# A change to a kernel

A Trainium2 kernel in raw Bass. Each change is traced through the code before it is run; then its result is given, and at the end why.

## The kernel

This version passes the check below. Parts that the changes do not touch are left out, as marked.

~~~python
from contextlib import ExitStack
import numpy as np
import concourse.bass as bass
from concourse import mybir
ALU = mybir.AluOpType
ACT = mybir.ActivationFunctionType
AX = mybir.AxisListType
F32 = mybir.dt.float32
BF16 = mybir.dt.bfloat16
I32 = mybir.dt.int32
P = 128
S = 2048
D = 128
HEADS, DK = 16, 8
TILES = S // P
CW = 512
CHUNKS = S // CW
TPC = CW // P
QUADS = HEADS // 4
UNITS = CHUNKS * QUADS
HIDDEN, RANK = 512, 16
HT = HIDDEN // P
DI, NST, DTR, CONV = 256, 16, 64, 4
HALVES = DI // P
LR, DDIM, UDIM = 4, 100, 50
EPS = 1e-5
MASKED = -1.0e30
LOWEST = -3.0e38
ROUND = 6
SPLIT_Q = (0, 0, 1, 1, 0, 2)
SPLIT_K = (0, 1, 0, 1, 2, 0)
ROWS = ROUND * DK
HALF = 64
NORMS = 8
H_BOUND = 19.99
CPG = P // NST
GROUPS = DI // CPG
PAIRS = GROUPS // 2
SUBS = 32 // CPG
def build(nc, a):
    ctx = ExitStack()
    with ctx:
        def sb(name, shape, dt=F32):
            return ctx.enter_context(nc.sbuf_tensor(name, shape, dt))
        def sem(name):
            return ctx.enter_context(nc.semaphore(name))
        banks = ctx.enter_context(nc.psum_tensor("bank", [P, 8, CW], F32))
        bank = [banks[:, i, :] for i in range(8)]
        st_bank = bank[0:3]
        pv_ps = bank[7]
        def slot_banks(k):
            return banks[:, 3 + 2 * (k % 2):5 + 2 * (k % 2), :]
# ... lines 53 to 64 left out
        qs = arena_q[:, 0:4096].bitcast(BF16).rearrange("p (b h t) -> p b h t", b=2, h=8)
        ks = arena_k[:, :].bitcast(BF16).rearrange("p (h t) -> p h t", h=8)
        vaug = arena_v[:, :].rearrange("p (j h e) -> p j h e", j=TILES, h=HEADS)
        parts = sb("parts", [P, 2, 2, 3, CW], BF16)
        probs = sb("probs", [P, 3, 4, CW])
# ... lines 70 to 85 left out
        NB, NH, NHC = 2, 2, 4
# ... lines 87 to 91 left out
        c_rep = sb("c_rep", [P, S])
        dtl = flat[0:DTR, S + 4 * CW:S + 8 * CW].bitcast(F32).rearrange("p (a t) -> p a t", a=2)
        sp_a, sp_b = ring[:, 0:2, :], ring[:, 2:4, :]
        carry = sb("carry", [P, GROUPS])
        relu = probs[:, 0, :, :]
        relu2 = probs[:, 1:3, :, :]
        ident = sb("ident", [P, P])
        ident_b = sb("ident_b", [P, P], BF16)
        ones = sb("ones", [P, P])
        mask_kq = sb("mask_kq", [P, P], BF16)
        mask_qk = sb("mask_qk", [P, P], BF16)
        sel = sb("sel", [P, SUBS, P])
        gather = sb("gather", [P, SUBS, 32])
        w_qkvo = sb("w_qkvo", [P, 4, D])
        w_fc = probs[:, 0, 0, :].rearrange("p (m e) -> p m e", m=HT)
        w_pj = probs[:, 0, 1, :]
        fb = sb("fb", [RANK, RANK])
        w_u = sb("w_u", [P, HT, RANK])
        w_v = sb("w_v", [RANK, D])
        gate = sb("gate", [P, 1])
        w_in = probs[:, 0, 2, :].rearrange("p (m e) -> p m e", m=4)
        conv_w = sb("conv_w", [P, HALVES, CONV])
        conv_b = sb("conv_b", [P, HALVES])
        w_x = probs[0:96, 0, 3, 0:DI]
        w_dt = sb("w_dt", [P, HALVES, DTR])
        b_dt = sb("b_dt", [P, HALVES])
        a_log = sb("a_log", [P, HALVES, NST])
        a_rows = sb("a_rows", [GROUPS, P])
        d_par = sb("d_par", [P, HALVES])
        w_out = probs[:, 0, 3, DI:]
        w_l = probs[:, 1, 0, 0:D]
        b_l = sb("b_l", [P, D])
        l_down = sb("l_down", [LR, DDIM])
        l_up = sb("l_up", [UDIM, LR])
        d_aux = probs[0:DDIM, 1, 0, D:2 * D]
        u_aux = probs[:, 1, 0, 2 * D:2 * D + UDIM]
        tern_fc = attn[:, 0, :, :]
        tern_pj = attn[:, 1, :, :].rearrange("p i e -> p (i e)")
# ... lines 130 to 164 left out
        def q_bank(c, m):
            return bank[(1 if c % 2 == 0 else 4) + m]
        def prep_bank(n):
            return bank[6 + n % 2]
# ... lines 169 to 171 left out
        def decay_bank(m):
            return bank[2 + m % 4]
        def group_of(m):
            c, r = divmod(m, GROUPS)
            hf, r = divmod(r, GROUPS // HALVES)
            return c, hf, r % 4, r // 4
        scratch = nc.dram_tensor("split_parts", (2, 3, P, S), BF16, kind="Internal").ap()
        x_in = [sem(f"x_in{c}") for c in range(CHUNKS)]
        wqkv_in, weights_in = sem("wqkv_in"), sem("weights_in")
        N_WEIGHTS = 22
        PREP_SLOTS = 11
        consts = sem("consts")
# ... lines 184 to 200 left out
        max_rows = [sem(f"max_rows{i}") for i in range(2)]
        sT_ps, exp_done, pv_done, pv_taken = sem("sT_ps"), sem("exp_done"), sem("pv_done"), sem("pv_taken")
        oT_ps, attn_done, attnT_ps, attnT_done = sem("oT_ps"), sem("attn_done"), sem("attnT_ps"), sem("attnT_done")
        wo_ps, sub_done = sem("wo_ps"), sem("sub_done")
# ... lines 205 to 207 left out
        dtl_ps, dtl_done, bc_ps, bc_taken = sem("dtl_ps"), sem("dtl_done"), sem("bc_ps"), sem("bc_taken")
        dt_ps, sp_a_done, sp_exp, sp_ln, delta_done, dxc_done = (sem(n) for n in ("dt_ps", "sp_a_done", "sp_exp", "sp_ln", "delta_done", "dxc_done"))
        bt_ps, diag_done, bm_ps, bnd_b_done, bnd_abs, bnd_exp, bnd_done = (sem(n) for n in ("bt_ps", "diag_done", "bm_ps", "bnd_b_done", "bnd_abs", "bnd_exp", "bnd_done"))
        over_done, over_ps, flag_done = sem("over_done"), sem("over_ps"), sem("flag_done")
        delta_ps, dxc_in, decay_done, bu_done, h_done, hc_done, hc_used = (
            sem(n) for n in ("delta_ps", "dxc_in", "decay_done", "bu_done", "h_done", "hc_done", "hc_used"))
        y_done, yout_ps, fin_ps, stored = (sem(n) for n in ("y_done", "yout_ps", "fin_ps", "stored"))
        clip_done, carry_set, carry_done, y_sum, y_clip = (sem(n) for n in ("clip_done", "carry_set", "carry_done", "y_sum", "y_clip"))
        eps_set = sem("eps_set")
        unit = [(u // QUADS, u % QUADS) for u in range(UNITS)]
        pieces = [[(i, m, g) for g in range(c + 1) for i in range(TPC) for m in range(2)] for c, _ in unit]
        steps = [TPC * (c + 1) for c, _ in unit]
        piece_base = [sum(len(p) for p in pieces[:u]) for u in range(UNITS + 1)]
        step_base = [sum(steps[:u]) for u in range(UNITS + 1)]
        FIRST = 2
        LEAD = 4
        STEPS = step_base[UNITS]
        PIECE_COST, STEP_COST = 110, 1000
        def queries(c, j):
            return CW - max(0, P * (j - TPC * c))
        def piece_keys(v, p):
            i, _, g = pieces[v][p]
            return CW if g < unit[v][0] else P * (i + 1)
        def deal_pieces():
            order = [(v, p) for v in range(FIRST, UNITS) for p in range(len(pieces[v]))]
            work = [0]
            for v, p in order:
                work.append(work[-1] + 2 * piece_keys(v, p) + PIECE_COST)
            room = [0]
            for c, n in zip([c for c, _ in unit], steps):
                for j in range(n):
                    room.append(room[-1] + queries(c, j) + STEP_COST)
            due = {max(step_base[v] - LEAD, 1): piece_base[v + 1] - piece_base[FIRST] for v in range(FIRST, UNITS)}
            at, done = [], 0
            for s in range(STEPS):
                rate = max([(work[n] - work[done]) / (room[t] - room[s]) for t, n in due.items() if t > s] + [0])
                upto = done
                while upto < len(order) and (work[upto + 1] + work[upto]) / 2 - work[done] < rate * (room[s + 1] - room[s]):
                    upto += 1
                upto = max([upto] + [n for t, n in due.items() if t == s + 1])
                at.append(order[done:upto])
                done = upto
            return at
        pieces_at = deal_pieces()
        turn_at = [[FIRST - 1]] + [[v for v in range(FIRST, UNITS) if (v, len(pieces[v]) - 1) in pieces_at[s - 1]]
                                   for s in range(1, STEPS)]
        def halves(s):
            todo = pieces_at[s]
            n = (len(todo) + 1 - s % 2) // 2
            return todo[:n], todo[n:]
# ... lines 258 to 271 left out
        def job_banks(kind, n):
            return slot_banks(job_at[kind, n])
        LAG = 3
        step_unit = [(u, j) for u in range(UNITS) for j in range(steps[u])]
        weigh_at = [[] for _ in range(2 * STEPS + LAG + 2)]
        for s_, (u, j) in enumerate(step_unit):
            weigh_at[2 * s_ + LAG + (j == 0)].append((u, j, 0))
            weigh_at[2 * s_ + LAG + 1].append((u, j, 1))
        ROUNDS = CHUNKS + 3
        LAST_PIECE = max(s for s in range(STEPS) if pieces_at[s])
        EARLY = [LAST_PIECE + 5, LAST_PIECE + 9]
        def in_round(k, lag):
            return 0 <= k - lag < CHUNKS
        Y_AT, YOUT_AT, STATS5, RSTD5_AT, NORM5, RSTD6_AT, NORM6 = 2, 3, 4, 5, 6, 7, 8
        XT3_AT, TAKE3_AT, FIN_AT, STATS7, RSTD7_AT, NORM7 = 9, 10, 11, 12, 13, 14
        SUM_LAG = 3
        Q = CHUNKS * PAIRS
        block = ctx.enter_context(nc.Block())
        @block.sync
        def _(sp):
# ... lines 292 to 320 left out
            def stack_q(c):
                for par in range(2):
                    for t in range(ROUND):
                        src = scratch[0, SPLIT_Q[t]].rearrange("(hp par d) t -> par d hp t", par=2, d=DK)[par]
                        row = HALF * par + DK * t
                        sp.dma_start(qs[row:row + DK, c % 2, :, :], src[:, :, CW * c:CW * (c + 1)]).then_inc(stacked[c], 16)
            def stack_k(c):
                for par in range(2):
                    for t in range(ROUND):
                        src = scratch[1, SPLIT_K[t]].rearrange("(hp par d) t -> par d hp t", par=2, d=DK)[par]
                        row = HALF * par + DK * t
                        sp.dma_start(ks[row:row + DK, :, CW * c:CW * (c + 1)],
                                     src[:, :, CW * c:CW * (c + 1)]).then_inc(stacked[c], 16)
            def store_parts(c):
                for m in range(2):
                    sp.wait_ge(parts_done, 2 * c + m + 1)
                    sp.dma_start(scratch[m, :, :, CW * c:CW * (c + 1)].rearrange("s p t -> p s t"),
                                 parts[:, c % 2, m, :, :]).then_inc(parts_stored[c], 16)
# ... lines 339 to 346 left out
            stack_k(1)
            for u, (c, quad) in enumerate(unit):
                if u in (4, 6):
                    store_parts(u // 2)
                    sp.wait_ge(parts_stored[u // 2], 32)
                    stack_k(u // 2)
                for c2 in range(2, CHUNKS):
                    if u in next(t for t in turn_at[step_base[QUADS * (c2 - 1)]:] if t)[:1]:
                        sp.wait_ge(sT_ps, 4 * step_base[QUADS * (c2 - 1)])
                        stack_q(c2)
                sp.wait_ge(maxT_done, u + 1)
                for n in range(4):
                    row = HALF * (n % 2) + ROWS
                    sp.dma_start(qs[row:row + 3, c % 2, 2 * quad + n // 2, :],
                                 maxT[3 * n:3 * n + 3, u % 2, :]).then_inc(max_rows[u % 2], 16)
            outr = a["out"][0].rearrange("(i p) e -> p i e", p=P)
# ... lines 363 to 365 left out
            sp.wait_ge(stored, 16 * CHUNKS)
        @block.gpsimd
        def _(pool):
            def chained(ins, n):
                ins.then_inc(consts, 1)
                pool.wait_ge(consts, n)
            chained(nc.gpsimd.memset(ident[:], 1.0), 1)
            chained(nc.gpsimd.affine_select(out=ident[:], in_=ident[:], compare_op=ALU.is_equal, fill=0.0, base=0,
                                            pattern=[[-1, P]], channel_multiplier=1), 2)
            nc.gpsimd.memset(ones[:], 1.0).then_inc(consts, 1)
            nc.gpsimd.memset(xT[:, 0:4], 0.0).then_inc(consts, 1)
            nc.gpsimd.tensor_copy(ident_b[:], ident[:]).then_inc(consts, 1)
            nc.gpsimd.memset(mask_kq[:], 0.0).then_inc(consts, 1)
            chained(nc.gpsimd.memset(mask_qk[:], 0.0), 7)
            nc.gpsimd.affine_select(out=mask_kq[:], in_=mask_kq[:], compare_op=ALU.is_ge, fill=MASKED, base=0,
                                    pattern=[[1, P]], channel_multiplier=-1).then_inc(consts, 1)
            nc.gpsimd.affine_select(out=mask_qk[:], in_=mask_qk[:], compare_op=ALU.is_ge, fill=MASKED, base=0,
                                    pattern=[[-1, P]], channel_multiplier=1).then_inc(consts, 1)
            nc.gpsimd.memset(vaug[:, :, :, DK:], 1.0).then_inc(consts, 1)
            pool.wait_ge(consts, 10)
            nc.gpsimd.memset(arena_k[32:64, :], two_ones).then_inc(pads, 1)
            pool.wait_ge(pads, 1)
            nc.gpsimd.memset(arena_k[96:P, :], two_ones).then_inc(pads, 1)
            pool.wait_ge(pads, 2)
            chained(nc.gpsimd.memset(sel[:], 0.0), 11)
            for g in range(4):
                chained(nc.gpsimd.affine_select(out=sel[:], in_=sel[:], compare_op=ALU.not_equal, fill=1.0,
                                                base=-32 * g, pattern=[[-CPG, SUBS], [-1, CPG], [0, NST]],
                                                channel_multiplier=1), 12 + g)
            chained(nc.gpsimd.memset(gather[:], 1.0), 16)
            chained(nc.gpsimd.affine_select(out=gather[:], in_=gather[:], compare_op=ALU.is_ge, fill=0.0, base=0,
                                            pattern=[[P, SUBS], [-NST, 32]], channel_multiplier=1), 17)
            chained(nc.gpsimd.affine_select(out=gather[:], in_=gather[:], compare_op=ALU.is_ge, fill=0.0, base=NST - 1,
                                            pattern=[[-P, SUBS], [NST, 32]], channel_multiplier=-1), 18)
            for k in range(ROUNDS):
                if in_round(k, 0):
                    for m in range(HT):
                        pool.wait_ge(relu_done, HT * k + m + 1)
                        if k >= 2:
                            pool.wait_ge(pj_ps, k - 1)
                        nc.gpsimd.tensor_tensor(relu2[:, k % 2, m, :], relu[:, m, :], relu[:, m, :],
                                                ALU.mult).then_inc(relu2_done, 1)
            def clip_input(q):
                b = bu_ring[q % NB]
                pool.wait_ge(bu_done, q + 1)
                nc.gpsimd.tensor_scalar(b, b, 10.0, -10.0, ALU.min, ALU.max).then_inc(clip_done, 1)
            def weigh_states(q):
                t = slice(CW * (q // PAIRS), CW * (q // PAIRS + 1))
                pool.wait_ge(h_done, 2 * (q + 1))
                if q >= NHC:
                    pool.wait_ge(hc_used, 2 * (q - NHC + 1))
                c_of_t = c_rep[:, t].rearrange("p (a t) -> p a t", a=1).to_broadcast([P, 2, CW])
                nc.gpsimd.tensor_tensor(hc_ring[q % NHC], h_ring[q % NH], c_of_t, ALU.mult).then_inc(hc_done, 1)
            pool.wait_ge(bc_taken, 2 * CHUNKS)
            clip_input(0)
            for q in range(Q):
# ... lines 422 to 425 left out
        def _(pe):
            mm, tr = pe.matmul, pe.transpose
            def transposed_chunk(k, c, src, dst):
                for i in range(TPC):
                    ins = tr(dst[:, P * i:P * (i + 1)], src[:, c % 2, i, :], ident[:, :])
                ins.then_inc(xT_ps[k], 1)
            def qkv(c):
# ... lines 433 to 448 left out
                ins.then_inc(qkv_ps, 1)
            pe.wait_ge(consts, 2)
            qkv(0)
            qkv(1)
            def slot(n):
                if n >= 2:
                    pe.wait_ge(prep_act, n - 1)
                return prep_bank(n)
# ... lines 457 to 504 left out
            for m in range(HT):
                mm(b9[:, P * m:P * (m + 1)], tern_fc[:, m, :], ident[:, :], start=(m == 0), stop=False,
                   skip_group_check=True)
                ins = mm(b9[:, P * m:P * (m + 1)], q1[:, :], uT[:, P * m:P * (m + 1)], start=False,
                         stop=(m == HT - 1), skip_group_check=True)
            ins.then_inc(prep_pe, 1)
            b10 = slot(10)
            pe.wait_ge(prep_act, 9)
            mm(b10[:, 0:D], w_l[:, :], ident[:, :], start=True, stop=False)
            mm(b10[:, 0:D], r2[:, :], uaT[:, :], start=False, stop=True).then_inc(prep_pe, 1)
            pe.wait_ge(xT_done[0], CHUNKS)
            pe.wait_ge(parts_done, 2 * CHUNKS)
            pe.wait_ge(v_taken, CHUNKS)
            pe.wait_ge(prep_act, PREP_SLOTS)
            pe.wait_ge(consts, 10)
            pe.wait_ge(pads, 2)
            def slot_free(kind, n):
                k = job_at[kind, n]
                if k >= 2:
                    kind, n = jobs[k - 2]
                    if kind == "piece":
                        pe.wait_ge(scores_max, n + 1)
                    elif kind == "max":
                        pe.wait_ge(maxT_done, n + 1)
                    elif kind == "out":
                        pe.wait_ge(attn_done, n + 1)
                    else:
                        pe.wait_ge(sub_done, n + 1)
            def scores(v, p):
                c, quad = unit[v]
                i, m, g = pieces[v][p]
                gp = piece_base[v] + p
                if p == 0 and quad == 0:
                    pe.wait_ge(stacked[c], 16 * 4 * ROUND)
                slot_free("piece", gp)
                b = job_banks("piece", gp)
                on_diag = g == c
                w = P * (i + 1) if on_diag else CW
                for par in range(2):
                    r = HALF * par
                    ins = mm(b[:, par, 0:w], qs[r:r + ROWS, c % 2, 2 * quad + m, P * i:P * (i + 1)],
                             ks[r:r + ROWS, 2 * quad + m, CW * g:CW * g + w], start=True, stop=not on_diag)
                if on_diag:
                    for par in range(2):
                        ins = mm(b[:, par, w - P:w], ident_b[:, :], mask_qk[:, :], start=False, stop=True)
                ins.then_inc(scores_ps, 1)
            def scores_T(u, j, m):
                c, quad = unit[u]
                q0 = CW - queries(c, j)
                on_diag = j >= TPC * c
                for par in range(2):
                    g = 4 * (step_base[u] + j) + 2 * m + par
                    if g >= 3:
                        pe.wait_ge(exp_done, g - 2)
                    r = HALF * par
                    ins = mm(st_bank[g % 3][:, q0:CW], ks[r:r + ROWS + 3, 2 * quad + m, P * j:P * (j + 1)],
                             qs[r:r + ROWS + 3, c % 2, 2 * quad + m, q0:CW], start=True, stop=not on_diag)
                    if not on_diag:
                        ins.then_inc(sT_ps, 1)
                if on_diag:
                    for par in range(2):
                        g = 4 * (step_base[u] + j) + 2 * m + par
                        mm(st_bank[g % 3][:, q0:q0 + P], ident_b[:, :], mask_kq[:, :], start=False,
                           stop=True).then_inc(sT_ps, 1)
            def weigh(u, j, part):
                c, quad = unit[u]
                s = step_base[u] + j
                q0 = max(0, P * (j - TPC * c))
                cut = q0 + (CW - q0 + 1) // 2
                lo, hi = (q0, cut) if part == 0 else (cut, CW)
                if part == 0:
                    if j == 0 and u:
                        pe.wait_ge(pv_taken, u)
                    pe.wait_ge(exp_done, 4 * (s + 1))
                for n in range(4):
                    ins = mm(pv_ps[32 * n:32 * n + 32, lo:hi], vaug[:, j, 4 * quad + n, :],
                             probs[:, s % 3, n, lo:hi], start=(j == 0 and part == 0),
                             stop=(j == steps[u] - 1 and part == 1), tile_position=(0, 32 * n),
                             skip_group_check=True)
                if part == 1:
                    ins.then_inc(pv_done, 1)
            def turn_max(v):
                pe.wait_ge(max_parts, v + 1)
                slot_free("max", v)
                m16 = job_banks("max", v)[:, 0, :].bitcast(BF16)
                for i in range(TPC):
                    ins = tr(m16[0:12, P * i:P * (i + 1)], maxparts[:, v % 2, i, :, :].rearrange("p n s -> p (n s)"),
                             ident_b[:, :])
                ins.then_inc(maxT_ps, 1)
            def turn_out(u):
                pe.wait_ge(pv_taken, u + 1)
                slot_free("out", u)
                b = job_banks("out", u)
                for i in range(TPC):
                    ins = tr(b[:, 0, P * i:P * (i + 1)], oT[:, u % 2, P * i:P * (i + 1)], ident[:, :])
                ins.then_inc(oT_ps, 1)
            def project_out(c):
                pe.wait_ge(attn_done, QUADS * (c + 1))
                slot_free("project", c)
                b = job_banks("project", c)
                for i in range(TPC):
                    ins = tr(b[:, 0, P * i:P * (i + 1)], attn[:, c % 2, i, :], ident[:, :])
                ins.then_inc(attnT_ps, 1)
                pe.wait_ge(attnT_done, c + 1)
                for i in range(TPC):
                    ins = mm(b[:, 1, P * i:P * (i + 1)], attnT[:, P * i:P * (i + 1)], w_qkvo[:, 3, :],
                             start=(i == 0), stop=(i == TPC - 1), skip_group_check=True)
                ins.then_inc(wo_ps, 1)
# ... lines 613 to 637 left out
            def up(c):
                pe.wait_ge(xn_done[1], c + 1)
                if c >= 3:
                    pe.wait_ge(xT_done[2], c - 2)
                transposed_chunk(1, c, xn, bank[0])
                pe.wait_ge(xT_done[1], c + 1)
                for m in range(HT):
                    if HT * c + m >= 2:
                        pe.wait_ge(relu_done, HT * c + m - 1)
                    mm(bank[1 + m % 2], fcT[:, P * m:P * (m + 1)], xTc[c], start=True, stop=True).then_inc(fc_ps, 1)
            def down(c):
                pe.wait_ge(relu2_done, HT * (c + 1))
                if c:
                    pe.wait_ge(x2_done, c)
                for i in range(TPC):
                    for m in range(HT):
                        ins = mm(bank[3][:, P * i:P * (i + 1)], relu2[:, c % 2, m, P * i:P * (i + 1)], pjT[:, m, :],
                                 start=(i == 0 and m == 0), stop=(m == HT - 1), skip_group_check=True)
                ins.then_inc(pj_ps, 1)
# ... lines 657 to 671 left out
            def mamba_transpose(c):
                pe.wait_ge(xn_done[2], c + 1)
                pe.wait_ge(xT_done[1], min(c + 3, CHUNKS))
                transposed_chunk(2, c, attn, bank[0])
            def x_projection(c):
                pe.wait_ge(silu_done, 4 * c + 3)
                for hf in range(HALVES):
                    ins = mm(bank[6][0:DTR, :], wxT[:, hf, 0:DTR], xc[:, hf, CW * c:CW * (c + 1)],
                             start=(hf == 0), stop=(hf == HALVES - 1))
                ins.then_inc(dtl_ps, 1)
                pe.wait_ge(silu_done, 4 * c + 4)
                for hf in range(HALVES):
                    ins = mm(bank[7], wbT[:, hf, :], xc[:, hf, CW * c:CW * (c + 1)],
                             start=(hf == 0), stop=(hf == HALVES - 1))
                ins.then_inc(bc_ps, 1)
                pe.wait_ge(dtl_done, c + 1)
                for hf in range(HALVES):
                    mm(bank[4 + hf], wdtT[:, P * hf:P * (hf + 1)], dtl[:, c % 2, :], start=True,
                       stop=True).then_inc(dt_ps, 1)
                for i in range(TPC):
                    for hf in range(HALVES):
                        t1 = CW * c + P * i
                        ins = mm(bank[6][:, NST * i:NST * (i + 1)], xc[:, hf, t1:t1 + P], wxT[:, hf, DTR:DTR + NST],
                                 start=(i == 0 and hf == 0), stop=(hf == HALVES - 1), skip_group_check=True)
                ins.then_inc(bt_ps, 1)
                pe.wait_ge(bc_taken, 2 * c + 1)
                for hf in range(HALVES):
                    ins = mm(bank[7], wcT[:, hf, :], xc[:, hf, CW * c:CW * (c + 1)],
                             start=(hf == 0), stop=(hf == HALVES - 1))
                ins.then_inc(bc_ps, 1)
            def spread_bmax(c):
                pe.wait_ge(diag_done, c + 1)
                for i in range(TPC):
                    ins = mm(bank[6][:, P * i:P * (i + 1)], ones[:, :], diag[:, i, :], start=(i == 0),
                             stop=(i == TPC - 1), skip_group_check=True)
                ins.then_inc(bm_ps, 1)
# ... lines 708 to 715 left out
                    spread_bmax(k - 3)
                if in_round(k, 1):
                    down(k - 1)
                if in_round(k, 2):
                    mamba_transpose(k - 2)
                    in_projection(k - 2)
                    x_projection(k - 2)
            pe.wait_ge(over_done, 1)
            mm(bank[5][0:1, 0:1], over[:, :], ones[:, 0:1], start=True, stop=True).then_inc(over_ps, 1)
            pe.wait_ge(consts, 18)
            pe.wait_ge(bc_taken, 2 * CHUNKS)
            pe.wait_ge(bnd_b_done, 2 * CHUNKS)
            pe.wait_ge(flag_done, 1)
            pe.wait_ge(silu_done, 4 * CHUNKS)
            def spread(dst, src, m):
                c, hf, blk, sub = group_of(m)
                rows = slice(32 * blk, 32 * blk + 32)
                return mm(dst, sel[rows, sub, :], src[rows, hf, CW * c:CW * (c + 1)], start=True, stop=True,
                          tile_position=(32 * blk, 0))
            def spread_both(q):
                if q >= 2:
                    pe.wait_ge(h_done, 2 * (q - 1))
                if q + 1 < Q:
                    pe.wait_ge(bu_done, q + 1)
                for i in range(2):
                    spread(decay_bank(2 * q + i), delta, 2 * q + i).then_inc(delta_ps, 1)
                if q + 1 < Q:
                    spread_dxc(q + 1)
            def spread_dxc(q):
                for i in range(2):
                    spread(dxc_ps[:, i, :], dxc, 2 * q + i).then_inc(dxc_in, 1)
            def sum_states(q):
                if q % (PAIRS // HALVES) == 0 and q:
                    pe.wait_ge(y_sum, q // (PAIRS // HALVES))
                pe.wait_ge(hc_done, q + 2)
                for m in range(2 * q, 2 * q + 4):
                    _, _, blk, sub = group_of(m)
                    mm(y_ps[32 * blk:32 * blk + 32, :], gather[:, sub, :], hc_ring[m // 2 % NHC][:, m % 2, :],
                       start=(sub == 0), stop=(sub == SUBS - 1), tile_position=(0, 32 * blk),
                       skip_group_check=True).then_inc(hc_used, 1)
            def out_projection(c):
                pe.wait_ge(y_done, 2 * (c + 1))
                if c:
                    pe.wait_ge(x4_done, c)
                for i in range(TPC):
                    t1 = CW * c + P * i
                    for hf in range(HALVES):
                        ins = mm(tail_ps[:, P * i:P * (i + 1)], sz[:, hf, t1:t1 + P], woutT[:, hf, :],
                                 start=(i == 0 and hf == 0), stop=(hf == HALVES - 1), skip_group_check=True)
                ins.then_inc(yout_ps, 1)
            def last_transpose(c):
                pe.wait_ge(xn_done[3], c + 1)
                pe.wait_ge(x3_done, c + 1)
                transposed_chunk(3, c, xn, tail_ps)
            def last_linear(c):
                pe.wait_ge(xT_done[3], c + 1)
                pe.wait_ge(x3_done, c + 1)
                for i in range(TPC):
                    mm(tail_ps[:, P * i:P * (i + 1)], xTc[c][:, P * i:P * (i + 1)], wlT[:, :],
                       start=(i == 0), stop=False, skip_group_check=True)
                    ins = mm(tail_ps[:, P * i:P * (i + 1)], ones[0:1, :], b_l[0:1, :],
                             start=False, stop=(i == TPC - 1), skip_group_check=True)
                ins.then_inc(fin_ps, 1)
# ... lines 779 to 797 left out
        def _(act):
            f = nc.scalar.activation
            def ln_rstd(k, c):
                t = TILES * k + TPC * c
                act.wait_ge(moments_of[k], c + 1)
                f(lnvar[:, t:t + TPC], moments[:, t:t + TPC, 1], ACT.Ln, bias=eps_col[:, 0:1]).then_inc(lnvar_of[k], 1)
                act.wait_ge(lnvar_of[k], c + 1)
                f(rstd[:, t:t + TPC], lnvar[:, t:t + TPC], ACT.Exp, scale=-0.5).then_inc(rstd_of[k], 1)
            def take_xT(k, c, src):
                act.wait_ge(xT_ps[k], c + 1)
                f(xTc[c], src, ACT.Copy).then_inc(xT_done[k], 1)
# ... lines 809 to 811 left out
                ln_rstd(0, c)
            def take_qkv(c):
                take_xT(0, c, bank[0])
                if c >= 2:
                    act.wait_ge(parts_stored[c - 2], 32)
                for m in range(2):
                    act.wait_ge(qkv_ps, 3 * c + m + 1)
                    f(parts[:, c % 2, m, 0, :], q_bank(c, m), ACT.Copy).then_inc(hi_done, 1)
                act.wait_ge(qkv_ps, 3 * c + 3)
                act.wait_ge(consts, 10)
                f(vaug[:, TPC * c:TPC * (c + 1), :, 0:DK],
                  bank[3].rearrange("p (i h d) -> p i h d", i=TPC, h=HEADS), ACT.Copy).then_inc(v_taken, 1)
            def middle_parts(c):
                for m in range(2):
                    act.wait_ge(resid_done, 2 * c + m + 1)
                    f(parts[:, c % 2, m, 1, :], resid[:, m, :], ACT.Copy).then_inc(mid_done, 1)
            take_qkv(0)
            take_qkv(1)
            middle_parts(0)
            def took(ins):
                ins.then_inc(prep_act, 1)
# ... lines 833 to 874 left out
            def take_max(u):
                act.wait_ge(maxT_ps, u + 1)
                if u >= 2:
                    act.wait_ge(max_rows[u % 2], 64 * (u // 2))
                f(maxT[:, u % 2, :], job_banks("max", u)[:, 0, :].bitcast(BF16)[0:12, 0:CW],
                  ACT.Copy).then_inc(maxT_done, 1)
            def take_out(u):
                act.wait_ge(pv_done, step_base[u + 1])
                if u >= 2:
                    act.wait_ge(oT_ps, u - 1)
                f(oT[:, u % 2, :], pv_ps, ACT.Copy).then_inc(pv_taken, 1)
            def take_projection(c):
                b = job_banks("project", c)
                act.wait_ge(attnT_ps, c + 1)
                if c:
                    act.wait_ge(wo_ps, c)
                f(attnT[:, :], b[:, 0, :], ACT.Copy).then_inc(attnT_done, 1)
                act.wait_ge(wo_ps, c + 1)
                f(sub[:, TPC * c:TPC * (c + 1), :].rearrange("p i e -> p (i e)"), b[:, 1, :],
                  ACT.Copy).then_inc(sub_done, 1)
            for u in range(FIRST - 1):
                take_max(u)
            for u, (c, _) in enumerate(unit):
                for j in range(steps[u]):
                    s_ = step_base[u] + j
                    q0 = max(0, P * (j - TPC * c))
                    for n in range(4):
                        act.wait_ge(sT_ps, 4 * s_ + n + 1)
                        if s_ >= 3:
                            act.wait_ge(pv_done, s_ - 2)
                        f(probs[:, s_ % 3, n, q0:CW], st_bank[(4 * s_ + n) % 3][:, q0:CW],
                          ACT.Exp, scale=DK ** -0.5).then_inc(exp_done, 1)
                        if n == 1 and j == 1 and u:
                            take_out(u - 1)
# ... lines 909 to 975 left out
            def decay(q):
                for m in (2 * q, 2 * q + 1):
                    c, hf, blk, sub = group_of(m)
                    g = GROUPS // HALVES * hf + SUBS * blk + sub
                    act.wait_ge(delta_ps, m + 1)
                    f(decay_bank(m), decay_bank(m), ACT.Exp, scale=neg_ag[:, g:g + 1]).then_inc(decay_done, 1)
            def keep_last(q):
                r = 2 * (q % PAIRS)
                act.wait_ge(h_done, 2 * (q + 1))
                f(carry[:, r:r + 2], h_ring[q % NH][:, :, CW - 1], ACT.Copy).then_inc(carry_done, 1)
# ... lines 986 to 1006 left out
        def _(dve):
            v = nc.vector
            step = [0]
            def chained(ins):
                ins.then_inc(dve_step, 1)
                step[0] += 1
                dve.wait_ge(dve_step, step[0])
            def ln_stats(k, c, tile_of):
                t = TILES * k + TPC * c
                for i in range(TPC):
                    ins = v.bn_stats(stats[:, t % (2 * TILES) + i, :], tile_of(i))
                ins.then_inc(stats_of[k], 1)
                dve.wait_ge(stats_of[k], c + 1)
                for i in range(TPC):
                    ins = v.bn_aggr(moments[:, t + i, :], stats[:, t % (2 * TILES) + i, :])
                ins.then_inc(moments_of[k], 1)
            def normalised(k, c, tile_of, out):
                t = TILES * k + TPC * c
                dve.wait_ge(rstd_of[k], c + 1)
                for i in range(TPC):
                    ins = v.tensor_scalar(out[:, c % 2, i, :], tile_of(i), moments[:, t + i, 0:1],
                                          rstd[:, t + i:t + i + 1], ALU.subtract, ALU.mult)
                return ins
            def x_tile(c):
                return lambda i: x[:, TPC * c + i, :]
            def ps_tile(b):
                return lambda i: b[:, P * i:P * (i + 1)]
            def pre_stats(k, c):
                ln_stats(k, c, x_tile(c))
            def pre_norm(k, j, c):
                if c >= 2:
                    dve.wait_ge(xT_ps[j], c - 1)
                normalised(k, c, x_tile(c), attn if j == 2 else xn).then_inc(xn_done[j], 1)
            def post_norm(k, c, tile_of, done):
                chained(normalised(k, c, tile_of, nrm))
                xs = x[:, TPC * c:TPC * (c + 1), :]
                v.tensor_tensor(xs, xs, nrm[:, c % 2, :, :], ALU.add).then_inc(done, 1)
                dve.wait_ge(done, c + 1)
            v.memset(eps_col[:, :], EPS).then_inc(eps_set, 1)
            def residual(c):
                if c:
                    dve.wait_ge(parts_done, 2 * c)
                for m in range(2):
                    dve.wait_ge(hi_done, 2 * c + m + 1)
                    v.tensor_tensor(resid[:, m, :], q_bank(c, m), parts[:, c % 2, m, 0, :],
                                    ALU.subtract).then_inc(resid_done, 1)
            def low_parts(c):
                for m in range(2):
                    dve.wait_ge(mid_done, 2 * c + m + 1)
                    v.tensor_tensor(parts[:, c % 2, m, 2, :], resid[:, m, :], parts[:, c % 2, m, 1, :],
                                    ALU.subtract).then_inc(parts_done, 1)
# ... lines 1058 to 1079 left out
            def ternary(out, w, col):
                n = w.shape[1]
                chained(v.tensor_scalar(tmp_w[:, 0, 0:n], w, scl[:, 2, col:col + 1], None, ALU.is_gt))
                chained(v.scalar_tensor_tensor(tmp_w[:, 1, 0:n], w, scl[:, 0, col:col + 1], tmp_w[:, 0, 0:n],
                                               ALU.is_lt, ALU.subtract))
                chained(v.scalar_tensor_tensor(tmp_w[:, 0, 0:n], tmp_w[:, 1, 0:n], -1.0, w, ALU.mult, ALU.subtract))
                chained(v.tensor_tensor(tmp_w[:, 1, 0:n], w, tmp_w[:, 0, 0:n], ALU.add))
                return v.tensor_scalar(out, tmp_w[:, 1, 0:n], scl[:, 1, col:col + 1], None, ALU.mult)
# ... lines 1088 to 1097 left out
            chained(v.tensor_scalar(neg_a[:, :, :], neg_a[:, :, :], -1.0, None, ALU.mult))
            v.tensor_reduce(a_max[:, :], neg_a[:, :, :], AX.X, ALU.max).then_inc(prep_dve, 1)
            residual(2)
            low_parts(2)
            residual(3)
            low_parts(3)
            def piece_max(w_, p):
                c, _ = unit[w_]
                i, m, g = pieces[w_][p]
                gp = piece_base[w_] + p
                w = CW if g < c else P * (i + 1)
                dve.wait_ge(scores_ps, gp + 1)
                v.tensor_reduce(maxcol[:, w_ % 2, i, 2 * m:2 * m + 2, g], job_banks("piece", gp)[:, :, 0:w], AX.X,
                                ALU.max).then_inc(scores_max, 1)
            def finish_max(w_):
                b = w_ % 2
                dve.wait_ge(scores_max, piece_base[w_ + 1])
                if w_ >= 2:
                    dve.wait_ge(maxT_ps, w_ - 1)
                chained(v.tensor_reduce(rowmax[:, b, :, :], maxcol[:, b, :, :, 0:unit[w_][0] + 1], AX.X, ALU.max))
                chained(v.tensor_scalar(maxparts[:, b, :, :, 0], rowmax[:, b, :, :], -1.0, None, ALU.mult))
                chained(v.scalar_tensor_tensor(maxres[:, b, :, :], rowmax[:, b, :, :], -1.0, maxparts[:, b, :, :, 0],
                                               ALU.mult, ALU.subtract))
                chained(v.tensor_copy(maxparts[:, b, :, :, 1], maxres[:, b, :, :]))
                v.tensor_tensor(maxparts[:, b, :, :, 2], maxres[:, b, :, :], maxparts[:, b, :, :, 1],
                                ALU.subtract).then_inc(max_parts, 1)
            def take_heads(u):
                c, quad = unit[u]
                o = job_banks("out", u)[:, 0, :].rearrange("p (i n e) -> p i n e", i=TPC, n=4)
                dve.wait_ge(oT_ps, u + 1)
                if c >= 2:
                    dve.wait_ge(attnT_ps, c - 1)
                chained(v.reciprocal(rsum[:, u % 2, :, :], o[:, :, :, DK]))
                v.tensor_tensor(attn[:, c % 2, :, 32 * quad:32 * quad + 32].rearrange("p i (n d) -> p i n d", n=4),
                                o[:, :, :, 0:DK],
                                rsum[:, u % 2, :, :].rearrange("p i (n a) -> p i n a", a=1).to_broadcast([P, TPC, 4, DK]),
                                ALU.mult).then_inc(attn_done, 1)
            def attention_stats(c):
                dve.wait_ge(sub_done, c + 1)
                ln_stats(1, c, lambda i: sub[:, TPC * c + i, :])
            def attention_norm(c):
                post_norm(1, c, lambda i: sub[:, TPC * c + i, :], x1_done)
                pre_stats(2, c)
            dve.wait_ge(consts, 10)
            for u in range(FIRST):
                for p in range(len(pieces[u])):
                    piece_max(u, p)
                finish_max(u)
            for u in range(UNITS):
                for j in range(steps[u]):
                    for w_, p in pieces_at[step_base[u] + j]:
                        piece_max(w_, p)
                        if p == len(pieces[w_]) - 1:
                            finish_max(w_)
                    if j == 2 and u:
                        take_heads(u - 1)
                    if step_base[u] + j == EARLY[0]:
                        for c in range(CHUNKS - 1):
                            attention_stats(c)
                        for c in range(CHUNKS - 1):
                            attention_norm(c)
                    if step_base[u] + j == EARLY[1]:
                        for c in range(2):
                            pre_norm(2, 1, c)
            take_heads(UNITS - 1)
            def largest_b(c):
                dve.wait_ge(bt_ps, c + 1)
                chained(v.tensor_reduce(bmax[:, c, :], bank[6][:, 0:TPC * NST].rearrange("p (i n) -> p i n", i=TPC),
                                        AX.X, ALU.max, apply_absolute_value=True))
                if c:
                    dve.wait_ge(bm_ps, c)
                for i in range(TPC):
                    ins = v.tensor_scalar(diag[:, i, :], ident[:, :], bmax[:, c, i:i + 1], None, ALU.mult)
                ins.then_inc(diag_done, 1)
            def take_dt(c):
                for hf in range(HALVES):
                    dve.wait_ge(dt_ps, 2 * c + hf + 1)
                    v.tensor_scalar(sp_a[:, hf, :], bank[4 + hf], b_dt[:, hf:hf + 1], 20.0, ALU.add,
                                    ALU.min).then_inc(sp_a_done, 1)
            def take_delta(c):
                for hf in range(HALVES):
                    dve.wait_ge(sp_ln, 2 * c + hf + 1)
                    v.tensor_scalar(delta[:, hf, CW * c:CW * (c + 1)], sp_a[:, hf, :], 1e-4, 10.0, ALU.add,
                                    ALU.min).then_inc(delta_done, 1)
                for hf in range(HALVES):
                    t = slice(CW * c, CW * (c + 1))
                    dve.wait_ge(delta_done, 2 * c + hf + 1)
                    v.tensor_tensor(dxc[:, hf, t], delta[:, hf, t], xc[:, hf, t], ALU.mult).then_inc(dxc_done, 1)
            def bound_input(c):
                dve.wait_ge(bm_ps, c + 1)
                for hf in range(HALVES):
                    dve.wait_ge(dxc_done, 2 * c + hf + 1)
                    v.tensor_tensor(bnd_b[:, hf, :], dxc[:, hf, CW * c:CW * (c + 1)], bank[6],
                                    ALU.mult).then_inc(bnd_b_done, 1)
# ... lines 1192 to 1232 left out
            def scan_input(q):
                c = q // PAIRS
                dve.wait_ge(dxc_in, 2 * (q + 1))
                if q >= NB:
                    dve.wait_ge(h_done, 2 * (q - NB + 1))
                b_of_t = b_rep[:, CW * c:CW * (c + 1)].rearrange("p (a t) -> p a t", a=1).to_broadcast([P, 2, CW])
                v.tensor_tensor(bu_ring[q % NB], dxc_ps, b_of_t, ALU.mult).then_inc(bu_done, 1)
            def ready_for_scan(m):
                q = m // 2
                dve.wait_ge(clip_done, q + 1)
                dve.wait_ge(decay_done, m + 1)
                if q >= NH:
                    dve.wait_ge(hc_done, q - NH + 1)
                    dve.wait_ge(carry_done, min(q - NH + 1, Q - PAIRS))
            def start_of(m):
                return carry[:, m % GROUPS:m % GROUPS + 1]
            def finish_y(c, hf):
                t = slice(CW * c, CW * (c + 1))
                n = 2 * c + hf
                dve.wait_ge(hc_used, GROUPS * c + GROUPS // HALVES * (hf + 1))
                v.scalar_tensor_tensor(y_a[:, hf, :], xc[:, hf, t], d_par[:, hf:hf + 1], y_ps,
                                       ALU.mult, ALU.add).then_inc(y_sum, 1)
                dve.wait_ge(y_sum, n + 1)
                v.tensor_scalar(y_b[:, hf, :], y_a[:, hf, :], 50.0, -50.0, ALU.min, ALU.max).then_inc(y_clip, 1)
                dve.wait_ge(y_clip, n + 1)
                v.tensor_tensor(sz[:, hf, t], y_b[:, hf, :], sz[:, hf, t], ALU.mult).then_inc(y_done, 1)
# ... lines 1259 to 1292 left out
            def plain_scan(m):
                v.tensor_tensor_scan(h_ring[m // 2 % NH][:, m % 2, :], decay_bank(m), bu_ring[m // 2 % NB][:, m % 2, :],
                                     start_of(m), ALU.mult, ALU.add).then_inc(h_done, 1)
# ... lines 1296 to 1315 left out
_INS = ['L0_attn_x', 'L0_attn_WQ', 'L0_attn_WK', 'L0_attn_WV', 'L0_attn_WO', 'L0_ffn_fast_b', 'L0_ffn_w_fc',
# ... lines 1317 to 1319 left out
def kernel(**inputs):
# ... lines 1321 to 1325 left out
    for name in _INS:
        arr = np.ascontiguousarray(inputs[name]).reshape(np.shape(inputs[name]) or (1, 1))
        arrays[f"in_{name}"] = arr
        aps[name] = nc.dram_tensor(f"in_{name}", arr.shape, mybir.dt.from_np(arr.dtype), kind="ExternalInput").ap()
    aps["out"] = nc.dram_tensor("out_x", (1, S, D), F32, kind="ExternalOutput").ap()
# ... lines 1331 to 1333 left out
~~~

## The check

Each version is built for the chip and then run in the instruction-level simulator with its race detector on. The run must end, and the outputs must be finite and agree with the reference within bounds. A version can fail by a data race, a semaphore race, a deadlock, NaN or inf, wrong values, a read of memory that it has not written, or a refusal by the build. The simulator fills memory that was never written with NaN and refuses most reads of bytes that still belong to an earlier tile.

## Change 1, to the kernel above

~~~diff
--- before.py
+++ after.py
@@ -98,7 +98,8 @@
         ident = sb("ident", [P, P])
         ident_b = sb("ident_b", [P, P], BF16)
         ones = sb("ones", [P, P])
-        mask_kq = sb("mask_kq", [P, P], BF16)
+        ident_s = sb("ident_s", [P, P], BF16)
+        mask_s = sb("mask_s", [P, P], BF16)
         mask_qk = sb("mask_qk", [P, P], BF16)
         sel = sb("sel", [P, SUBS, P])
         gather = sb("gather", [P, SUBS, 32])
@@ -214,6 +215,7 @@
         y_done, yout_ps, fin_ps, stored = (sem(n) for n in ("y_done", "yout_ps", "fin_ps", "stored"))
         clip_done, carry_set, carry_done, y_sum, y_clip = (sem(n) for n in ("clip_done", "carry_set", "carry_done", "y_sum", "y_clip"))
         eps_set = sem("eps_set")
+        masked = sem("masked")
         unit = [(u // QUADS, u % QUADS) for u in range(UNITS)]
         pieces = [[(i, m, g) for g in range(c + 1) for i in range(TPC) for m in range(2)] for c, _ in unit]
         steps = [TPC * (c + 1) for c, _ in unit]
@@ -223,6 +225,8 @@
         LEAD = 4
         STEPS = step_base[UNITS]
         PIECE_COST, STEP_COST = 110, 1000
+        def diag_steps(u, j):
+            return TPC * u + max(0, j - TPC * unit[u][0])
         def queries(c, j):
             return CW - max(0, P * (j - TPC * c))
         def piece_keys(v, p):
@@ -375,28 +379,44 @@
             nc.gpsimd.memset(ones[:], 1.0).then_inc(consts, 1)
             nc.gpsimd.memset(xT[:, 0:4], 0.0).then_inc(consts, 1)
             nc.gpsimd.tensor_copy(ident_b[:], ident[:]).then_inc(consts, 1)
-            nc.gpsimd.memset(mask_kq[:], 0.0).then_inc(consts, 1)
-            chained(nc.gpsimd.memset(mask_qk[:], 0.0), 7)
-            nc.gpsimd.affine_select(out=mask_kq[:], in_=mask_kq[:], compare_op=ALU.is_ge, fill=MASKED, base=0,
-                                    pattern=[[1, P]], channel_multiplier=-1).then_inc(consts, 1)
+            nc.gpsimd.memset(mask_qk[:], 0.0).then_inc(consts, 1)
+            nc.gpsimd.memset(mask_s[:], 0.0).then_inc(consts, 1)
+            chained(nc.gpsimd.memset(ident_s[:], 0.0), 8)
+            chained(nc.gpsimd.affine_select(out=ident_s[:], in_=ident_s[:], compare_op=ALU.not_equal, fill=1.0, base=HALF,
+                                            pattern=[[-1, P]], channel_multiplier=1), 9)
+            chained(nc.gpsimd.affine_select(out=ident_s[:], in_=ident_s[:], compare_op=ALU.not_equal, fill=1.0, base=-HALF,
+                                            pattern=[[-1, P]], channel_multiplier=1), 10)
+            chained(nc.gpsimd.affine_select(out=mask_s[0:HALF, :], in_=mask_s[0:HALF, :], compare_op=ALU.is_ge,
+                                            fill=MASKED, base=HALF, pattern=[[-1, P]], channel_multiplier=1), 11)
+            chained(nc.gpsimd.affine_select(out=mask_s[HALF:P, :], in_=mask_s[HALF:P, :], compare_op=ALU.is_ge,
+                                            fill=MASKED, base=0, pattern=[[-1, P]], channel_multiplier=1), 12)
             nc.gpsimd.affine_select(out=mask_qk[:], in_=mask_qk[:], compare_op=ALU.is_ge, fill=MASKED, base=0,
                                     pattern=[[-1, P]], channel_multiplier=1).then_inc(consts, 1)
             nc.gpsimd.memset(vaug[:, :, :, DK:], 1.0).then_inc(consts, 1)
-            pool.wait_ge(consts, 10)
+            pool.wait_ge(consts, 14)
             nc.gpsimd.memset(arena_k[32:64, :], two_ones).then_inc(pads, 1)
             pool.wait_ge(pads, 1)
             nc.gpsimd.memset(arena_k[96:P, :], two_ones).then_inc(pads, 1)
             pool.wait_ge(pads, 2)
-            chained(nc.gpsimd.memset(sel[:], 0.0), 11)
+            chained(nc.gpsimd.memset(sel[:], 0.0), 15)
             for g in range(4):
                 chained(nc.gpsimd.affine_select(out=sel[:], in_=sel[:], compare_op=ALU.not_equal, fill=1.0,
                                                 base=-32 * g, pattern=[[-CPG, SUBS], [-1, CPG], [0, NST]],
-                                                channel_multiplier=1), 12 + g)
-            chained(nc.gpsimd.memset(gather[:], 1.0), 16)
+                                                channel_multiplier=1), 16 + g)
+            chained(nc.gpsimd.memset(gather[:], 1.0), 20)
             chained(nc.gpsimd.affine_select(out=gather[:], in_=gather[:], compare_op=ALU.is_ge, fill=0.0, base=0,
-                                            pattern=[[P, SUBS], [-NST, 32]], channel_multiplier=1), 17)
+                                            pattern=[[P, SUBS], [-NST, 32]], channel_multiplier=1), 21)
             chained(nc.gpsimd.affine_select(out=gather[:], in_=gather[:], compare_op=ALU.is_ge, fill=0.0, base=NST - 1,
-                                            pattern=[[-P, SUBS], [NST, 32]], channel_multiplier=-1), 18)
+                                            pattern=[[-P, SUBS], [NST, 32]], channel_multiplier=-1), 22)
+            for u, (c, _) in enumerate(unit):
+                for j in range(TPC * c, steps[u]):
+                    s_ = step_base[u] + j
+                    q0 = P * (j - TPC * c)
+                    for m in range(2):
+                        pool.wait_ge(exp_done, 4 * s_ + 2 * m + 2)
+                        now = probs[:, s_ % 3, 2 * m:2 * m + 2, q0:q0 + P]
+                        nc.gpsimd.affine_select(out=now, in_=now, compare_op=ALU.is_ge, fill=0.0, base=0,
+                                                pattern=[[0, 2], [1, P]], channel_multiplier=-1).then_inc(masked, 1)
             for k in range(ROUNDS):
                 if in_round(k, 0):
                     for m in range(HT):
@@ -516,7 +536,7 @@
             pe.wait_ge(parts_done, 2 * CHUNKS)
             pe.wait_ge(v_taken, CHUNKS)
             pe.wait_ge(prep_act, PREP_SLOTS)
-            pe.wait_ge(consts, 10)
+            pe.wait_ge(consts, 14)
             pe.wait_ge(pads, 2)
             def slot_free(kind, n):
                 k = job_at[kind, n]
@@ -545,27 +565,22 @@
                     ins = mm(b[:, par, 0:w], qs[r:r + ROWS, c % 2, 2 * quad + m, P * i:P * (i + 1)],
                              ks[r:r + ROWS, 2 * quad + m, CW * g:CW * g + w], start=True, stop=not on_diag)
                 if on_diag:
-                    for par in range(2):
-                        ins = mm(b[:, par, w - P:w], ident_b[:, :], mask_qk[:, :], start=False, stop=True)
+                    for one, cut in ((ident_b, mask_qk), (ident_s, mask_s)):
+                        for par in range(2):
+                            r = HALF * par
+                            ins = mm(b[:, par, w - P:w], one[r:r + HALF, :], cut[r:r + HALF, :], start=False,
+                                     stop=(one is ident_s))
                 ins.then_inc(scores_ps, 1)
             def scores_T(u, j, m):
                 c, quad = unit[u]
                 q0 = CW - queries(c, j)
-                on_diag = j >= TPC * c
                 for par in range(2):
                     g = 4 * (step_base[u] + j) + 2 * m + par
                     if g >= 3:
                         pe.wait_ge(exp_done, g - 2)
                     r = HALF * par
-                    ins = mm(st_bank[g % 3][:, q0:CW], ks[r:r + ROWS + 3, 2 * quad + m, P * j:P * (j + 1)],
-                             qs[r:r + ROWS + 3, c % 2, 2 * quad + m, q0:CW], start=True, stop=not on_diag)
-                    if not on_diag:
-                        ins.then_inc(sT_ps, 1)
-                if on_diag:
-                    for par in range(2):
-                        g = 4 * (step_base[u] + j) + 2 * m + par
-                        mm(st_bank[g % 3][:, q0:q0 + P], ident_b[:, :], mask_kq[:, :], start=False,
-                           stop=True).then_inc(sT_ps, 1)
+                    mm(st_bank[g % 3][:, q0:CW], ks[r:r + ROWS + 3, 2 * quad + m, P * j:P * (j + 1)],
+                       qs[r:r + ROWS + 3, c % 2, 2 * quad + m, q0:CW], start=True, stop=True).then_inc(sT_ps, 1)
             def weigh(u, j, part):
                 c, quad = unit[u]
                 s = step_base[u] + j
@@ -576,6 +591,8 @@
                     if j == 0 and u:
                         pe.wait_ge(pv_taken, u)
                     pe.wait_ge(exp_done, 4 * (s + 1))
+                    if j >= TPC * c:
+                        pe.wait_ge(masked, 2 * diag_steps(u, j) + 2)
                 for n in range(4):
                     ins = mm(pv_ps[32 * n:32 * n + 32, lo:hi], vaug[:, j, 4 * quad + n, :],
                              probs[:, s % 3, n, lo:hi], start=(j == 0 and part == 0),
@@ -722,7 +739,7 @@
                     x_projection(k - 2)
             pe.wait_ge(over_done, 1)
             mm(bank[5][0:1, 0:1], over[:, :], ones[:, 0:1], start=True, stop=True).then_inc(over_ps, 1)
-            pe.wait_ge(consts, 18)
+            pe.wait_ge(consts, 22)
             pe.wait_ge(bc_taken, 2 * CHUNKS)
             pe.wait_ge(bnd_b_done, 2 * CHUNKS)
             pe.wait_ge(flag_done, 1)
@@ -818,7 +835,7 @@
                     act.wait_ge(qkv_ps, 3 * c + m + 1)
                     f(parts[:, c % 2, m, 0, :], q_bank(c, m), ACT.Copy).then_inc(hi_done, 1)
                 act.wait_ge(qkv_ps, 3 * c + 3)
-                act.wait_ge(consts, 10)
+                act.wait_ge(consts, 14)
                 f(vaug[:, TPC * c:TPC * (c + 1), :, 0:DK],
                   bank[3].rearrange("p (i h d) -> p i h d", i=TPC, h=HEADS), ACT.Copy).then_inc(v_taken, 1)
             def middle_parts(c):
@@ -1138,7 +1155,7 @@
             def attention_norm(c):
                 post_norm(1, c, lambda i: sub[:, TPC * c + i, :], x1_done)
                 pre_stats(2, c)
-            dve.wait_ge(consts, 10)
+            dve.wait_ge(consts, 14)
             for u in range(FIRST):
                 for p in range(len(pieces[u])):
                     piece_max(u, p)
~~~

### Trace

1. The hunks in order.
   - SBUF: `mask_kq` goes; `ident_s` and `mask_s` come, both [128,128] BF16.
   - New semaphore `masked`.
   - New helper `diag_steps(u, j)`.
   - Pool constants are rebuilt with `consts` renumbered (10→14, 18→22), then a new Pool loop runs `affine_select` over `probs`.
   - PE `consts` wait 10→14.
   - `scores`: the 128-row mask matmul becomes two 64-row ones per `par`.
   - `scores_T`: the mask matmuls go; every matmul now has stop=True and increments `sT_ps`.
   - `weigh`: a wait on `masked` in diagonal steps.
   - PE wait 18→22; Activation and Vector waits 10→14.

2. Count of `consts`. Increments: `ident` 1 and 2, `ones` 3, `xT` 4, `ident_b` 5, `mask_qk` memset 6, `mask_s` memset 7, `ident_s` memset 8 with a wait for 8. Four chained selects give 9, 10, 11, 12; `mask_qk` select 13; `vaug` memset 14. Then `sel` is 15, its loop 16 to 19, `gather` 20, 21, 22. Each total equals the literal beside it. The wait for 8 covers all three memsets before any select reads them. `vaug`'s ones are the 14th increment, and Activation waits for 14 before writing the `0:DK` part. Values 1 to 5 keep their meaning, so `pe.wait_ge(consts, 2)` is unaffected. Pool reaches 14 without waiting on any other engine, so the larger waits cannot close a cycle.

3. `ident_s`. The first select keeps the input where 64 + p − i ≠ 0 and fills 1.0 at i = p + 64. The second fills 1.0 at i = p − 64. Rows 0..63 therefore carry a one in columns 64..127, and rows 64..127 in columns 0..63. The memset gave the other entries 0.0. No part is unwritten.

4. `mask_s`. The lower half keeps 0 where 64 + p − k ≥ 0: it is the causal row p + 64. For the upper half, `mask_s[HALF:P, :]` has base=0 and multiplier 1. Is the channel counted from the slice's first partition or from partition 0? From the slice start, partition 64 holds causal row 0, which is what step 5 needs. From zero it would hold row 64 and mask too few keys in rows 0..63. The Trainium skill does not state the select's channel origin, and the other printed selects all start at partition 0. An index counted within the operand is the natural reading, and the two bases, HALF and 0, agree with it. This remains a modest risk.

5. The new matmuls in `scores`. out[i,k] = Σp one[p,i]·cut[p,k]. For par 0, `ident_b[0:64]` adds causal rows 0..63 and `ident_s[0:64]` adds rows 64..127. For par 1, `ident_b[64:128]` adds rows 64..127 and `ident_s[64:128]` adds rows 0..63. Every row gets its mask exactly once, and the other products are 0·(−1e30) = 0. The columns are `w - P:w`, inside the `0:w` that the start=True matmul wrote, so the written bits are set on all quadrants and the terms add.

6. Do different row tiles write one bank together? "TensorE: Matmul & The Clock Gate" in the Trainium skill allows overlap across row groups, and the PSUM page makes two row tiles in one bank a collision. Bank `b[:, 0]` gets rows 0..47, then 0..63 twice; bank `b[:, 1]` gets rows 64..111, then 64..127 twice. Each bank stays with its own row half through the piece. The next user of the slot waits in `slot_free` for `scores_max` or its equivalent. The last issued matmul carries `scores_ps`, and the skill has matmuls completing in program order. The order `one` outer, `par` inner does not mix the banks.

7. `scores_T`. Bank `g % 3` is reused at g + 3, from the other row half. The wait `exp_done >= g - 2` for index g means exponent g − 3 has finished, so the old contents were read and the old write is complete. At g=3 it waits for 1; at the last, g=639, for 637. The removed block held no wait of its own. `sT_ps` still increments once per g in order, so Activation's `4 * s_ + n + 1` and the sync queue's `4 * step_base[...]` keep their meanings. The main matmul writes `q0:CW`, exactly what the exponential reads.

8. Values of the unmasked exponential. Future keys are now exponentiated against a maximum taken over past keys only. Could this overflow? Only with a scaled difference over about 88. The inputs are not printed, but queries and keys come from normalised rows with DK=8 and a scale of 8^-0.5; ordinary weights give differences of a few units. The select fills 0.0 by position, so even a large value does not enter the product. A small risk of an intermediate inf remains.

9. The Pool mask geometry. `now` is [128, 2, 128] with pattern [[0,2],[1,P]] and multiplier −1: keep where query − key ≥ 0. Keys are on partitions and queries start at q0 = P·(j − 4c), so this is the removed `mask_kq`. For u=0, j=0: q0=0, columns 0..127. For u=0, j=3: q0=384, columns 384..511. For u=15, j=15: s_=159, slot 0, q0=384. Columns after q0+P are wholly causal. The operand is FP32 SBUF, legal for Pool.

10. Order before the mask. m=0 waits for 4s+2 exponentials, m=1 for 4s+4; those are n=0,1 and n=2,3. While Pool handles n=0,1, Activation writes n=2,3, at other bytes. Successive selects touch disjoint heads, so the Q7 cores need no wait between them.

11. Order after the mask. `weigh` waits `2 * diag_steps(u, j) + 2`. u=0,j=0: 2. u=0,j=3: 8. u=4,j=4: diag_steps 16, wait 34; the Pool has made 32 increments for four units and the two of this step reach 34. u=15,j=15: 63, wait 128, and 16·4·2 = 128. Part 1 follows part 0 on PE even where j=0 puts both in one `weigh_at` slot, so it inherits the wait. One engine makes all the `masked` increments.

12. Slot reuse. Activation writes `probs[:, s_ % 3]` after `pv_done >= s_ - 2`, which is step s_−3 weighed, and that weigh waited on `masked`. The Pool write is thus ordered before the overwrite through PE. Later `relu` and `relu2` alias `probs`; `relu` follows `fc_ps`, which PE issues after the last weigh, and `relu2` follows `relu_done`.

13. Deadlock. The Pool mask loop needs only `exp_done`. Exponentials need `sT_ps` and `pv_done` of three steps back; that weigh needs masks of its own step, whose exponentials are already complete. The chain goes strictly backward in steps. The `relu2` work behind the loop belongs to the phase after attention, so nothing in attention waits for it.

14. Space: +256 bytes per partition net and one more semaphore; the totals cannot be formed. Row slices start at 0 or 64 with 64 rows, as legal row halves. The left-out lines (`qkv`, `in_projection`, `bound_scan` and others) show no use of `mask_kq` that can be judged.

15. Weighing. No race, cycle or miscount follows from the printed lines. The riskiest new access is Pool's in-place write of `probs` between exponential and matmul, closed by `pe.wait_ge(masked, 2 * diag_steps(u, j) + 2)`. The remaining doubts are the channel origin in `mask_s[HALF:P, :]` and the range of the unmasked exponential. The forecast is a pass.

Verdict before the run: it passes the check (chance of passing: 85 in 100).

### Result

The version passed the check. It also gave the right result on a Trainium2 chip.

## Why change 1 passed

A near version failed with a data race:

~~~text
RaceCondition: Serialization hazard (Pool instruction with Q7 core 4 reading SBUF partitions 64-79 then Pool instruction with Q7 core 0 reading SBUF partitions 64-79): the earlier instruction is Pool instruction #15 and engine Pool is only synchronized with Pool instructions through #14 when the current instruction issues; two Q7 cores both reading, or both writing, the same 16 SBUF partitions at the same time can corrupt data and hang the Pool engine (seen on trn2 hardware). Make the Pool engine wait for the earlier instruction's completion before it issues the current one.
Earlier instruction:
[cut]
~~~

From that version to this one:

~~~diff
--- before.py
+++ after.py
@@ -385,10 +385,10 @@
             chained(nc.gpsimd.affine_select(out=ident_s[:], in_=ident_s[:], compare_op=ALU.not_equal, fill=1.0, base=HALF,
                                             pattern=[[-1, P]], channel_multiplier=1), 9)
-            nc.gpsimd.affine_select(out=ident_s[:], in_=ident_s[:], compare_op=ALU.not_equal, fill=1.0, base=-HALF,
-                                    pattern=[[-1, P]], channel_multiplier=1).then_inc(consts, 1)
-            nc.gpsimd.affine_select(out=mask_s[0:HALF, :], in_=mask_s[0:HALF, :], compare_op=ALU.is_ge, fill=MASKED,
-                                    base=HALF, pattern=[[-1, P]], channel_multiplier=1).then_inc(consts, 1)
-            nc.gpsimd.affine_select(out=mask_s[HALF:P, :], in_=mask_s[HALF:P, :], compare_op=ALU.is_ge, fill=MASKED,
-                                    base=0, pattern=[[-1, P]], channel_multiplier=1).then_inc(consts, 1)
+            chained(nc.gpsimd.affine_select(out=ident_s[:], in_=ident_s[:], compare_op=ALU.not_equal, fill=1.0, base=-HALF,
+                                            pattern=[[-1, P]], channel_multiplier=1), 10)
+            chained(nc.gpsimd.affine_select(out=mask_s[0:HALF, :], in_=mask_s[0:HALF, :], compare_op=ALU.is_ge,
+                                            fill=MASKED, base=HALF, pattern=[[-1, P]], channel_multiplier=1), 11)
+            chained(nc.gpsimd.affine_select(out=mask_s[HALF:P, :], in_=mask_s[HALF:P, :], compare_op=ALU.is_ge,
+                                            fill=MASKED, base=0, pattern=[[-1, P]], channel_multiplier=1), 12)
             nc.gpsimd.affine_select(out=mask_qk[:], in_=mask_qk[:], compare_op=ALU.is_ge, fill=MASKED, base=0,
                                     pattern=[[-1, P]], channel_multiplier=1).then_inc(consts, 1)
~~~

The easiest place to break is the Pool constant setup. `mask_s[HALF:P, :]` starts at partition 64, and a Pool compute instruction counts its Q7 cores from the operand's start, so core 0 serves partitions 64-79. In a full-height select such as those on `ident_s[:]`, core 4 serves them. The rule comes from the message: two cores may not both read, or both write, the same 16 partitions without a wait.

The near version issued the second `ident_s` select and both `mask_s` selects with plain `.then_inc(consts, 1)`. The printed message names core 4 and then core 0 reading 64-79. The likely pair is the second `ident_s` select and the `mask_s[HALF:P, :]` select, since `mask_s[0:HALF, :]` uses only cores 0 to 3.

Here `chained(..., 10)` and `chained(..., 11)` make Pool wait before the offset select. `chained(..., 12)` makes it wait again before the full-height `mask_qk` select, whose core 4 returns to those partitions. All increments come from Pool, and each literal equals the running total, so each wait covers everything before it.

The new in-place write of `probs` is ordered separately: `exp_done` before it, and `pe.wait_ge(masked, 2 * diag_steps(u, j) + 2)` before the matmuls read it.

The trace in hindsight. The forecast was right. Steps 2 and 11 carried it: the `consts` totals and the `masked` counts (2, 8, 34, 128) recount correctly. Step 2 recorded the "Four chained selects" but not why Pool must wait before and after the offset select, and no step tested the core map of the operand starting at partition 64. Step 10's reason, "disjoint heads", is not what suffices under the message's rule; those selects are safe because they also all start at partition 0 and keep each core on its own partitions. Step 4 guessed the channel origin. The pass hardly settles it, because `mask_qk` and `mask_s` feed only the maximum, where too little masking may merely raise it. Step 8's inf doubt is settled for the tested inputs. Step 14 left the left-out lines unjudged.

To carry over. When a Pool compute instruction gets an operand that does not start at partition 0, check for a completion wait between it and neighbouring Pool instructions on both sides whose different start puts another Q7 core on the same 16 partitions, even where the tensors differ.
